# A change to a kernel

A Trainium2 kernel in raw Bass. Each change is traced through the code before it is run; then its result is given, and at the end why.

## The inputs

The reference program's inputs, by name, type and shape:

~~~text
x: float32 [4, 512, 256]
ctx_1024: float32 [4, 512, 256]
mask_Bx1x1xS2_if0: int32 [4, 1, 1, 512]
g_xattn: float32 [1]
g_ffn: float32 [1]
L0_xattn_wq: float32 [256, 256]
L0_xattn_bq: float32 [256]
L0_xattn_wk: float32 [256, 256]
L0_xattn_bk: float32 [256]
L0_xattn_wv: float32 [256, 256]
L0_xattn_bv: float32 [256]
L0_xattn_gqw: float32 [512, 1]
L0_xattn_gkw: float32 [512, 1]
L0_xattn_wo: float32 [256, 256]
L0_xattn_bo: float32 [256]
L0_ffn_Wq: float32 [256, 256]
L0_ffn_bq: float32 [256]
L0_ffn_Wk: float32 [256, 256]
L0_ffn_bk: float32 [256]
L0_ffn_Wv: float32 [256, 256]
L0_ffn_bv: float32 [256]
L0_ffn_Wo: float32 [256, 256]
L0_ffn_bo: float32 [256]
L0_ffn_router_w: float32 [256, 1]
L0_ffn_router_b: float32 [1]
L0_ffn_W1: float32 [4, 256, 1024]
L0_ffn_b1: float32 [4, 1024]
L0_ffn_W2: float32 [4, 1024, 256]
L0_ffn_b2: float32 [4, 256]
L0_ffn_ln1_g: float32 [256]
L0_ffn_ln1_b: float32 [256]
L0_ffn_ln2_g: float32 [256]
L0_ffn_ln2_b: float32 [256]
~~~

## The kernel

This version passes the check below. Parts that the changes do not touch are left out, as marked.

~~~python
import numpy as np
import concourse.bass as bass
from concourse import mybir
from contextlib import ExitStack
fp32 = mybir.dt.float32
fp32r = mybir.dt.float32r
int32 = mybir.dt.int32
uint32 = mybir.dt.uint32
ALU = mybir.AluOpType
ACT = mybir.ActivationFunctionType
AX = mybir.AxisListType
def gated_block_kernel(nc, x, ctx, g_xattn, g_ffn, wq, bq, wk, bk, wv, bv, gqw, gkw, wo, bo,
                       Wq, Bq, Wk, Bk, Wv, Bv, Wo, Bo, router_w, router_b, W1, b1, W2, b2,
                       ln1_g, ln1_b, ln2_g, ln2_b, out):
    B, S, D = x.shape
    H = 16
    DH = D // H
    E, _, F = W1.shape
    P = 128
    TT = S // P
    KD = D // P
    NT = B * TT
# ... lines 23 to 25 left out
    SCALE = DH ** -0.5
    G = 4
    HG = H // G
    SLOT = 256
    SA = SLOT // P
# ... lines 31 to 37 stand in the diff
    xf_dram = nc.dram_tensor("xf_dram", (NTOK, D), fp32, kind="Internal").ap()
    es = ExitStack()
    with es:
# ... lines 41 to 46 left out
        cols = sb("cols", [P, 5, KD])
        gqw_col = sb("gqw_col", [P, TT])
        gkw_row = sb("gkw_row", [P, S])
        rows_bc = sb("rows_bc", [P, 9, D])
        BO, BO2, BV, G1, B1, RW, G2, B2, GRW = range(9)
        b1_col = sb("b1_col", [P, E * NF])
        rb_col = sb("rb_col", [P, 1])
        gates = sb("gates", [P, 2])
        tg = sb("tg", [P, 2])
        mhalf = sb("mhalf", [P, TT])
        gsum = sb("gsum", [P, 4])
        bG = sb("bG", [P, 2 * KD])
        ident = sb("ident", [P, P])
        t_a = sb("t_a", [P, TT, D])
        t_r = sb("t_r", [P, TT, D])
        aT = sb("aT", [P, KD, S])
        t1 = sb("t1", [P, S])
# ... lines 64 to 66 left out
        gk = sb("gk", [P, KD])
        gkb = sb("gkb", [P, KD])
# ... lines 69 to 83 left out
        with ExitStack() as attention:
# ... lines 85 to 95 left out
            HL = att("HL", [P, 4, 2, S], fp32r)
            QS = att("QS", [P, H // 2, S], fp32r)
            KS = att("KS", [P, H // 2, S], fp32r)
            V1b = att("V1b", [P, TT, H, 2 * DH])
        V1 = (V1a, V1b)
        w_sb = {n: w_first[:, KD * i:KD * (i + 1), :] for i, n in enumerate(("wq", "wk", "wv", "wo"))}
        w_sb.update({n: w_second[:, KD * i:KD * (i + 1), :] for i, n in enumerate(("Wq", "Wk", "Wv", "Wo"))})
        C1 = oC[:, KD:2 * KD, :]
        xin, cin = xc[:, 0:TT, :], xc[:, TT:2 * TT, :]
        xT, cT = xcT[:, 0:KD, :], xcT[:, KD:2 * KD, :]
        oT = oC[:, 0:KD, :]
# ... lines 107 to 116 left out
        before = sb("before", [P, P])
# ... lines 118 to 138 left out
        pos_i, lo_i = sb("pos_i", [P, NT], int32), sb("lo_i", [P, NT], int32)
        out_rows = out.rearrange("b s d -> (b s) d")
# ... lines 141 to 150 stand in the diff
        rg_done, xg_done, csum_done, g4_done, gk_done, t1_done, o_done, xb_done, x1_done, src_done, res_done = sems(
            "rg_done xg_done csum_done g4_done gk_done t1_done o_done xb_done x1_done src_done res_done")
        xT_full, cT_full, gv_full, Q_full, V_full, Y_full, sT_full, qk_full, v_full, O_full, A_full = sems(
            "xT_full cT_full gv_full Q_full V_full Y_full sT_full qk_full v_full O_full A_full")
# ... lines 155 to 161 stand in the diff
            "w2_loaded route_step onehot_done counts_full ends_ready tok_id")
        slot_x_loaded, slot_x1_loaded, slot_ids, slot_free, xb_ready, slot_out, out_stored, slot_T, slot_xh, slot_xT_done = sems(
            "slot_x_loaded slot_x1_loaded slot_ids slot_free xb_ready slot_out out_stored slot_T slot_xh slot_xT_done")
        hot_done, ids_full, ids_ready = sems("hot_done ids_full ids_ready")
        hid_full, hid_done, hid_split, slot_mv, slot_ve, slot_rstd, z_step, y_full, y_free, w_high, w_split_dve, x0_ready, w_early, xg1_done, x1b_done, early_split, xf_last, ids0_ready = sems(
# ... lines 167 to 174 stand in the diff
        def pair_of(g, hh):
            return 2 * g + hh // 2, hh % 2
# ... lines 177 to 179 left out
            return slice(64 * c, 64 * c + n)
        UNITS = 16 * G
# ... lines 182 to 188 stand in the diff
        EVICT = {-91: ("cT", 0), -89: ("cT", 1), -88: ("xT", 0), -87: ("xT", 1), -49: ("sT", 0), -48: ("sT", 1),
# ... lines 190 to 203 stand in the diff
        FIRST_LAYERS = {14 + 14 * i: i for i in range(E * KD)}
        EARLY = [(w, part) for w in (0, 1, 3) for part in range(2)]
        SPLITS = {202 + 4 * i: i for i in range(2 * 3)}
        SECOND_LAYERS = {144 + 10 * i: i for i in range(2 * E)}
# ... lines 208 to 226 stand in the diff
            def load_weight(n, ap, s):
                sp.dma_start(w_sb[n][:, :, :], ap.rearrange("(k p) n -> p k n", p=P)).then_inc(s, 16)
            def load_batch(b):
                wait(sp, x1_stored, b * 16)
                wait(sp, src_done, b * TT)
# ... lines 232 to 257 stand in the diff
                sp.wait_ge(m_stored, b * 16 * G + 16 * (g + 1))
                for c in range(2):
# ... lines 260 to 277 stand in the diff
                for hh in range(HG):
                    for gg in range(2):
                        pair, c = pair_of(2 * t + gg, hh)
# ... lines 281 to 292 stand in the diff
                sp.dma_start(W1_sb[:, e * KD + k, :], W1[e, k * P:(k + 1) * P, :]).then_inc(w_early if e < 1 else w2_loaded, 16)
            def load_second(e, half):
                if e == 0 and half == 0:
                    for s, v in ((x1_stored, B * 16), (src_done, B * TT), (cT_full, B * 2), (t1_done, B * 2), (csum_done, B * 2),
                                 (Q_full, B * 2), (V_full, B * 2), (Y_full, B * 2)):
                        sp.wait_ge(s, v)
                    sp.dma_start(b1_col[:, :], b1.rearrange("e (f p) -> p (e f)", p=P), allow_slow_non_contiguous=True).then_inc(w2_loaded, 16)
                    sp.dma_start(b2_bc[:, :, :], b2.partition_broadcast(P)).then_inc(w2_loaded, 16)
                n = NF // 2
                sp.dma_start(W2_sb[e][:, half * n:(half + 1) * n, :], W2[e, half * n * P:(half + 1) * n * P, :].rearrange("(k p) d -> p k d", p=P)).then_inc(w_early if e < 2 else w2_loaded, 16)
            for u in range(BEGIN, END):
# ... lines 304 to 314 stand in the diff
                    load_first(FIRST_LAYERS[u] // KD, FIRST_LAYERS[u] % KD)
                if u in SECOND_LAYERS:
                    load_second(SECOND_LAYERS[u] // 2, SECOND_LAYERS[u] % 2)
            sp.wait_ge(xf_done, B * TT)
            sp.dma_start(xf_dram[(B - 1) * S:B * S, :].rearrange("(t p) d -> p t d", p=P), t_r[:, :, :]).then_inc(xf_last, 16)
        def pool_program(pool):
# ... lines 321 to 326 left out
            def rsqrt(b, l):
                steps[0] += 1
                pool.wait_ge(mv_done[l], b * TT + TT)
                nc.gpsimd.tensor_scalar(var_eps[:, :], mv[l][:, :, 1], EPS, None, ALU.add).then_inc(ve_done, 1)
# ... lines 331 to 333 left out
            def token_rows(dram, b):
                return dram[b * S:(b + 1) * S, :].rearrange("(t p) d -> p t d", p=P)
            def scale(b):
                rsqrt(b, 0)
                nc.gpsimd.tensor_tensor(rg[:, :], rstd[0][:, :], gqw_col[:, :], ALU.mult).then_inc(rg_done, 1)
# ... lines 339 to 350 stand in the diff
                pool.wait_ge(x1b_done, b * TT + TT)
                pool.dma_start(token_rows(x1_dram, b), xin[:, :, :]).then_inc(x1_stored, 16)
            def residual(b):
                pool.wait_ge(sT_full, b * 2 + 2)
                for t in range(TT):
                    nc.gpsimd.tensor_tensor(t_a[:, t, :], t_a[:, t, :], rows_bc[:, BO2, :], ALU.add).then_inc(res_done, 1)
                pool.wait_ge(res_done, b * TT + TT)
                pool.dma_start(token_rows(res_dram, b), t_a[:, :, :]).then_inc(res_stored, 16)
# ... lines 359 to 366 left out
            def ffn_input(b):
                for t in range(TT):
                    pool.wait_ge(xn_done, b * TT + t + 1)
                    nc.gpsimd.tensor_tensor(t_r[:, t, :], t_r[:, t, :], rows_bc[:, G1, :], ALU.mult).then_inc(xfm_done, 1)
                for t in range(TT):
                    pool.wait_ge(xfm_done, b * TT + t + 1)
                    nc.gpsimd.tensor_tensor(t_r[:, t, :], t_r[:, t, :], rows_bc[:, B1, :], ALU.add).then_inc(xf_done, 1)
                pool.wait_ge(xf_done, b * TT + TT)
                pool.dma_start(token_rows(xf_dram, b), t_r[:, :, :]).then_inc(xf_stored, 16)
                if b < B - 1:
                    pool.wait_ge(xf_stored, b * 16 + 16)
# ... lines 378 to 384 stand in the diff
            src_scale(0)
            store_x1(0)
            residual(0)
            def split_early(w, part):
                n = (KD, NF)[w % 2] // 2
                whole, high, low = [t[:, part * n:(part + 1) * n, :] for t in expert_weights(w)]
# ... lines 391 to 398 stand in the diff
            def routing_constants():
                pool.wait_ge(sc_full, END)
# ... lines 401 to 410 left out
            def normalised(b, g):
                pool.wait_ge(rec_done, b * G + g + 1)
                wait(pool, aT_done, b * 2 + g // 2)
                nc.gpsimd.tensor_tensor(an[:, :, g % 2, :], av_v[:, :, 0:DH], rec[:, :].unsqueeze(2).broadcast_to([P, S // 32, DH]), ALU.mult).then_inc(an_done, 1)
            for u in range(BEGIN, END + OVER):
                for b, what in at(GPSIMD, u):
# ... lines 417 to 428 left out
                    elif what == "ln2":
                        ffn_scale(b)
                    elif what == "xf":
                        ffn_input(b)
                if u in SPLITS:
                    split_early(*EARLY[SPLITS[u]])
            routing_constants()
# ... lines 436 to 445 stand in the diff
                elif task == "cT":
                    act.wait_ge(cT_full, b * 2 + i + 1)
                    nc.scalar.activation(cT[:, i, :], bank[:, :], ACT.Identity).then_inc(cT_done, 1)
                elif task == "sT":
                    act.wait_ge(sT_full, b * 2 + i + 1)
                    nc.scalar.activation(srcT[:, i, :], bank[:, :], ACT.Identity).then_inc(sT_done, 1)
# ... lines 452 to 458 stand in the diff
                act.wait_ge(sc_full, u + 1)
                if c == 0:
                    wait(act, pv_done, (n - 8) // 2 + 1)
# ... lines 462 to 467 stand in the diff
                for b, (task, i) in at(EVICT, u):
                    side_work(task, i, b)
            tail_act(act)
        def dve_program(dve):
            bn = [0]
            def stats_of(b, l, src, t):
                if t < TT:
                    bn[0] += 1
                    nc.vector.bn_stats(stats[:, t, :], src[:, t, :]).then_inc(bn_done, 1)
                if t == TT:
                    dve.wait_ge(bn_done, bn[0])
# ... lines 479 to 485 stand in the diff
                    if i == 0:
                        wait(dve, mv_done[1], b * TT)
                    stats_of(b, 0, xin, i)
                elif task == "scale":
                    if i == 0:
                        dve.wait_ge(rg_done, b + 1)
                        wait(dve, res_stored, b * 16)
# ... lines 493 to 498 stand in the diff
                                                   op0=ALU.mult, op1=ALU.add, accum_out=csum[:, i:i + 1]).then_inc(csum_done, 1)
                elif task == "gv":
                    dve.wait_ge(gv_full, b + 1)
                    nc.vector.tensor_tensor(g4[:, :], bank[:, 0:2 * KD], bG[:, :], ALU.add).then_inc(g4_done, 1)
                    dve.wait_ge(g4_done, b + 1)
# ... lines 504 to 519 stand in the diff
                    r = xin[:, 2 * i:2 * i + 2, :].rearrange("p t d -> p (t d)")
                    nc.vector.scalar_tensor_tensor(r, bank[:, :], tg[:, 0:1], r, ALU.mult, ALU.add).then_inc(x1_done, 1)
                elif task == "x1":
                    if i in (0, 2):
                        dve.wait_ge(x1_done, b * 2 + i // 2 + 1)
# ... lines 525 to 527 left out
                elif task == "src":
                    if i == 0:
                        dve.wait_ge(rstd_done[1], b + 1)
                    nc.vector.tensor_scalar(t_a[:, i, :], xin[:, i, :], mv[1][:, i, 0:1], rstd[1][:, i:i + 1], ALU.subtract, ALU.mult).then_inc(src_done, 1)
                elif task in "qk":
                    j = i + 2 * (task == "k")
                    dve.wait_ge(hi_done, b * 4 + j + 1)
                    nc.vector.scalar_tensor_tensor(HL[:, j, 1, :], bank[:, :], cols[:, 3 + j // 2, i:i + 1],
                                                   HL[:, j, 0, :].bitcast(fp32), ALU.add, ALU.subtract).then_inc(lo_done, 1)
                elif task == "v":
                    dve.wait_ge(v_full, b * 2 + i + 1)
                    nc.vector.tensor_tensor(V1[b % 2][:, 2 * i:2 * i + 2, :, 0:DH], bank[:, :].rearrange("p (t h d) -> p t h d", t=2, h=H),
                                            rows_bc[:, BV:BV + 1, :].rearrange("p o (h d) -> p o h d", h=H).broadcast_to([P, 2, H, DH]), ALU.add).then_inc(v_done, 1)
                elif task == "O":
# ... lines 542 to 544 left out
                    nc.vector.tensor_tensor(r, bank[:, :], r, ALU.add).then_inc(r_done, 1)
                elif task == "r":
                    if i in (0, 2):
                        dve.wait_ge(r_done, b * 2 + i // 2 + 1)
                    if i == 0:
                        dve.wait_ge(mv_done[1], min(b + 2, B) * TT)
# ... lines 551 to 557 stand in the diff
                    nc.vector.tensor_tensor_reduce(out=t1[:, 0:D], in0=t_r[:, i, :], in1=rows_bc[:, GRW, :], scale=1.0, scalar=0.0,
                                                   op0=ALU.mult, op1=ALU.add, accum_out=kb[:, i:i + 1]).then_inc(dot_done, 1)
# ... lines 560 to 564 left out
                elif task == "xn":
                    if i == 0:
                        dve.wait_ge(rstd_done[2], b + 1)
                    nc.vector.tensor_scalar(t_r[:, i, :], t_r[:, i, :], mv[2][:, i, 0:1], rstd[2][:, i:i + 1], ALU.subtract, ALU.mult).then_inc(xn_done, 1)
                elif task == "av":
                    dve.wait_ge(pv_done, b * 16 + 4 * i + 4)
                    wait(dve, an_done, b * G + i)
                    nc.vector.transpose(av[:, :], pv[:, :]).then_inc(av_done, 1)
                elif task == "rec":
                    dve.wait_ge(av_done, b * G + i + 1)
                    nc.vector.reciprocal(rec[:, :], av_v[:, :, DH]).then_inc(rec_done, 1)
                elif task == "aT":
                    dve.wait_ge(an_done, b * G + i + 1)
                    nc.vector.transpose(aT[:, i // 2, :], an[:, :, :, :].rearrange("p n g d -> p (n g d)")).then_inc(aT_done, 1)
            def row_maximum(m):
                g, u, chunk, c = maximum_of(m)
                to = 8 * u + 4 * c + chunk
                dve.wait_ge(A_full, m + 1)
                nc.vector.reduce_max(mx[:, to:to + 1], amax[m % 3][:, :], AX.X).then_inc(max_done, 1)
                if m % 16 == 15:
                    dve.wait_ge(max_done, m + 1)
                    nc.vector.tensor_scalar(mneg[:, 0:16], mx[:, :], -1.0, None, ALU.mult).then_inc(mneg_done, 1)
                    dve.wait_ge(mneg_done, 2 * g + 1)
                    nc.vector.scalar_tensor_tensor(mneg[:, 16:32], mx[:, :], -1.0, mneg[:, 0:16].bitcast(fp32), ALU.mult, ALU.subtract).then_inc(mneg_done, 1)
                    dve.wait_ge(mneg_done, 2 * g + 2)
                    wait(dve, m_stored, 16 * (g - 1))
                    nc.vector.transpose(mT[:, g % 2, :], mneg[:, :].bitcast(fp32)).then_inc(mT_done, 1)
            for t in range(TT + 1):
# ... lines 593 to 625 stand in the diff
                for b, tasks in at(VECTOR, u):
                    for task, i in tasks:
                        side_work(task, i, b)
            split_weights(dve, nc.vector, w_split_dve, (2,))
            side_work("O", 0, B - 1)
            side_work("r", 0, B - 1)
            side_work("r", 1, B - 1)
            side_work("O", 1, B - 1)
            for task, tiles in (("r", range(2, TT + 1)), ("dot", range(TT))):
                for t in tiles:
# ... lines 636 to 644 stand in the diff
                last = nc.tensor.matmul(bank[:, :], w[:, k, c * P:(c + 1) * P], src[:, k, :], start=(k == 0), stop=(k == KD - 1))
                if k == KD - 1:
                    last.then_inc(full, 1)
            def tokens_out(bank, w, j, src, tt, full):
                t = 2 * j + tt
                for k in range(KD):
                    last = nc.tensor.matmul(bank[:, tt * D:(tt + 1) * D], src[:, k, t * P:(t + 1) * P], w[:, k, :], start=(k == 0), stop=(k == KD - 1))
# ... lines 652 to 665 stand in the diff
                elif task == "gv":
                    pe.wait_ge(xT_done, b * 2 + 2)
                    pe.wait_ge(csum_done, b * 2 + 2)
                    for a, (w, s) in enumerate((("wq", xsum), ("wk", csum))):
                        for c in range(KD):
                            for k in range(KD):
                                last = nc.tensor.matmul(bank[:, a * KD + c:a * KD + c + 1], w_sb[w][:, k, c * P:(c + 1) * P], s[:, k:k + 1], start=(k == 0), stop=(k == KD - 1))
                    last.then_inc(gv_full, 1)
                elif task == "Q":
                    features_out(bank, w_sb["wq"], i, xT, half, Q_full)
                elif task == "V":
                    features_out(bank, w_sb["wv"], i, cT, half, V_full)
                elif task == "Y":
# ... lines 679 to 686 stand in the diff
                elif task == "v":
                    tokens_out(bank, w_sb["Wv"], i, srcT, half, v_full)
                elif task == "O":
                    pe.wait_ge(aT_done, b * 2 + 2)
                    tokens_out(bank, w_sb["Wo"], i, aT, half, O_full)
# ... lines 692 to 698 stand in the diff
            def score(u):
                g, kc, c = u // 16, u // 4 % 4, u % 2
                if u % 16 == 0:
                    pe.wait_ge(m_loaded[g % 2], 32 * (g // 2 + 1))
                wait(pe, exp_done, u - 1)
                rows, pair = rows_of(c, 50), 2 * (g % G) + u // 2 % 2
                nc.tensor.matmul(sc[c][:, :], KS[rows, pair, kc * P:(kc + 1) * P], QS[rows, pair, :], start=True, stop=True).then_inc(sc_full, 1)
            def weighted_values(r):
                b, g, kc = r // 16, r // 4, r % 4
                pe.wait_ge(exp_done, 4 * r + 4)
                if kc == 0:
                    if g % G == 0:
                        pe.wait_ge(v_done, b * 2 + 2)
                    wait(pe, av_done, g)
                for hh in range(HG):
                    pair, c = pair_of(g % G, hh)
                    last = nc.tensor.matmul(pv[32 * hh:32 * hh + 32, :], V1[b % 2][:, kc, 8 * c + pair, :],
                                            probs[:, (2 * r + hh // 2) % 8, c * 512:(c + 1) * 512], start=(kc == 0), stop=(kc == TT - 1))
# ... lines 717 to 728 stand in the diff
                if u % 2 == 0:
# ... lines 730 to 750 left out
        def expert_slots(eng):
            first = 0
            for e in range(E):
                end = eng.value_load(ends_i[0:1, e:e + 1], min_val=e + 1, max_val=MAXS - (E - 1 - e))
                yield e, first, end
                first = end
        LATE = (2, 4, 5, 6, 7)
        def split_weights(eng, ops, done, which):
            for w in which:
                whole, high, low = expert_weights(w)
                eng.wait_ge(w_high, LATE.index(w) + 1)
                ops.tensor_tensor(low, whole, high.bitcast(fp32), ALU.subtract).then_inc(done, 1)
        def tail_pool(pool):
            def load_rows(to, dram, at, s):
                for a in range(SA):
                    nc.gpsimd.indirect_dma_start(to[:, a, :], None, dram, bass.IndirectOffsetOnAxis(ap=at[:, a:a + 1], axis=0)).then_inc(s, 16)
            nc.gpsimd.iota(ids_now[:, :], [[0, SA]], base=PAD, channel_multiplier=0).then_inc(ids0_ready, 1)
            pool.wait_ge(x1_stored, B * 16)
            pool.wait_ge(xf_stored, (B - 1) * 16)
# ... lines 770 to 813 left out
        def tail_act(act):
            act.wait_ge(w2_loaded, W2_LOADS * 16)
            act.wait_ge(pv_done, B * 16)
# ... lines 817 to 819 left out
            act.wait_ge(res_stored, B * 16)
            act.wait_ge(ends_ready, 1)
            act.sem_inc(hid_done, 4)
            def x_high(n):
                act.wait_ge(slot_T, n + 1)
                nc.scalar.activation(slot_xT[:, 0, :, :].rearrange("p k n -> p (k n)"), side[0][:, :], ACT.Identity).then_inc(slot_xh, 1)
# ... lines 826 to 836 left out
        def tail_dve(dve):
            dve.wait_ge(keys_ready, B)
            dve.wait_ge(dot_done, B * (TT + 2))
            dve.wait_ge(bn_done, B * 3 * TT)
# ... lines 841 to 855 left out
            for t in range(TT):
                nc.vector.scalar_tensor_tensor(t_r[:, t, :], t_r[:, t, :], mv[2][:, t, 0:1], rows_bc[:, G1, :], ALU.subtract, ALU.mult).then_inc(xg1_done, 1)
            dve.wait_ge(counts_full, 1)
            count = pv[:, E * NT:2 * E * NT].rearrange("p (e t) -> p e t", e=E)
# ... lines 860 to 1036 left out
~~~

## The check

Each version is built for the chip and then run in the instruction-level simulator with its race detector on. The run must end, and the outputs must be finite and agree with the reference within bounds. A version can fail by a data race, a semaphore race, a deadlock, NaN or inf, wrong values, a read of memory that it has not written, or a refusal by the build. The simulator fills memory that was never written with NaN and refuses most reads of bytes that still belong to an earlier tile.

## Change 1, to the kernel above

~~~diff
--- before.py
+++ after.py
@@ -31,7 +31,6 @@
     MAXS = NTOK // SLOT + E - 1
     COLS = (MAXS + 1) * SA
     PAD = 2 * NTOK
-    qk_dram = nc.dram_tensor("qk_dram", (4, 2, P, S), fp32, kind="Internal").ap()
     m_dram = nc.dram_tensor("m_dram", (2, 32, 4, 32), fp32, kind="Internal").ap()
     x1_dram = nc.dram_tensor("x1_dram", (NTOK, D), fp32, kind="Internal").ap()
     res_dram = nc.dram_tensor("res_dram", (NTOK, D), fp32, kind="Internal").ap()
@@ -141,10 +140,13 @@
         amax = [psum(f"amax{i}", [P, 512]) for i in range(3)]
         sc, side = [[psum(f"{n}{i}", [P, 512]) for i in range(2)] for n in ("sc", "side")]
         pv = psum("pv", [P, 512])
+        BANKS = side + sc + amax + [pv]
         SEMS = {}
         def sems(names):
             return [SEMS.setdefault(n, sem(n)) for n in names.split()]
-        x_loaded, c_loaded, w_loaded, W_loaded, gates_loaded = sems("x_loaded c_loaded w_loaded W_loaded gates_loaded")
+        x_loaded, c_loaded, W_loaded, gates_loaded = sems("x_loaded c_loaded W_loaded gates_loaded")
+        wv_loaded, wq_loaded, wk_loaded, wo_loaded = sems("wv_loaded wq_loaded wk_loaded wo_loaded")
+        gqw_loaded, rows_s_loaded, cols_loaded, bo_loaded, rows_loaded, bo_ready = sems("gqw_loaded rows_s_loaded cols_loaded bo_loaded rows_loaded bo_ready")
         pool_ready, stack_ready, v1_ready, consts_ready, gates_ready = sems("pool_ready stack_ready v1_ready consts_ready gates_ready")
         bn_done, ve_done = sems("bn_done ve_done")
         mv_done, rstd_done = sems("mv_done0 mv_done1 mv_done2"), sems("rstd_done0 rstd_done1 rstd_done2")
@@ -155,7 +157,7 @@
         xT_done, cT_done, sT_done, hi_done, lo_done, v_done, max_done, mneg_done, mT_done = sems(
             "xT_done cT_done sT_done hi_done lo_done v_done max_done mneg_done mT_done")
         m_stored, x1_stored, res_stored, xf_stored, r_loaded = sems("m_stored x1_stored res_stored xf_stored r_loaded")
-        m_loaded, qk_stored, stack_loaded = sems("m_loaded0 m_loaded1"), sems("qk_stored0 qk_stored1 qk_stored2 qk_stored3"), sems("stack0 stack1 stack2 stack3")
+        m_loaded, stack_loaded = sems("m_loaded0 m_loaded1"), sems("stack0 stack1 stack2 stack3")
         sc_full, exp_done, pv_done, av_done, rec_done, an_done, aT_done = sems("sc_full exp_done pv_done av_done rec_done an_done aT_done")
         r_done, dot_done, xn_done, xfm_done, xf_done, keys_ready = sems("r_done dot_done xn_done xfm_done xf_done keys_ready")
         w2_loaded, route_step, onehot_done, counts_full, ends_ready, tok_id = sems(
@@ -167,8 +169,9 @@
             "hid_full hid_done hid_split slot_mv slot_ve slot_rstd z_step y_full y_free w_high w_split_dve x0_ready w_early xg1_done x1b_done early_split xf_last ids0_ready")
         av_v = av[:, :].rearrange("p (n d) -> p n d", d=32)
         pool_passed, dve_passed = sems("pool_passed dve_passed")
-        W_LOADS, W_LOADS2 = 2 + 5 + 8 + 1 + 4, 3 + 16
-        CONSTS = 12
+        W_LOADS2 = 3 + 16
+        EARLY_CONSTS, CONSTS = 6, 11
+        STACK = 24 * 16
         POOL_CONSTS = 6
         EARLY_LOADS, W2_LOADS = KD + 2 * 2, (E - 1) * KD + 2 * (E - 2) + 2
         TOK_CONSTS = 6
@@ -182,7 +185,7 @@
         AHEAD = 24
         PV_AFTER = 5
         BLOCKS = {-92: ("cT", 0, 0), -90: ("cT", 1, 0), -89: ("xT", 0, 0), -88: ("xT", 1, 0), -82: ("gv", 0, 0),
-                  -81: ("Q", 0, 0), -80: ("Q", 0, 1), -78: ("V", 0, 0), -77: ("V", 0, 1), -76: ("Q", 1, 0), -74: ("Q", 1, 1), -73: ("V", 1, 0), -72: ("V", 1, 1),
+                  -81: ("V", 0, 0), -80: ("V", 0, 1), -78: ("Q", 0, 0), -77: ("Q", 0, 1), -76: ("V", 1, 0), -74: ("V", 1, 1), -73: ("Q", 1, 0), -72: ("Q", 1, 1),
                   -68: ("Y", 0, 0), -66: ("Y", 0, 1), -65: ("Y", 1, 0), -64: ("Y", 1, 1), -50: ("sT", 0, 0), -49: ("sT", 1, 0),
                   -46: ("q", 0, 0), -45: ("q", 0, 1), -44: ("q", 1, 0), -42: ("q", 1, 1), -41: ("k", 0, 0), -40: ("k", 0, 1), -38: ("k", 1, 0), -37: ("k", 1, 1),
                   -36: ("v", 0, 0), -34: ("v", 0, 1), -33: ("v", 1, 0), -32: ("v", 1, 1), 72: ("O", 0, 0), 74: ("O", 0, 1), 75: ("O", 1, 0), 76: ("O", 1, 1)}
@@ -190,14 +193,13 @@
                  -44: ("q", 0), -41: ("q", 1), -39: ("k", 0), -36: ("k", 1)}
         VECTOR = {-103: (("x", 0),), -101: (("x", 1),), -100: (("x", 2),), -98: (("x", 3), ("x", TT)),
                   -93: (("scale", 0),), -92: (("scale", 1),), -91: (("scale", 2), ("scale", 3)), -88: (("cT", 0),), -86: (("cT", 1),), -81: (("gv", 0),),
-                  -79: (("Q", 0),), -76: (("V", 0),), -73: (("Q", 1),), -71: (("V", 1),), -65: (("Y", 0),), -64: (("x1", 0),), -62: (("x1", 1),),
+                  -79: (("V", 0),), -76: (("Q", 0),), -73: (("V", 1),), -71: (("Q", 1),), -65: (("Y", 0),), -64: (("x1", 0),), -62: (("x1", 1),),
                   -63: (("Y", 1),), -61: (("x1", 2),), -60: (("x1", 3), ("x1", TT)), -56: (("src", 0), ("src", 1)), -54: (("src", 2), ("src", 3)),
                   -43: (("q", 0),), -40: (("q", 1),), -38: (("k", 0),), -35: (("k", 1),), -33: (("v", 0),), -31: (("v", 1),),
                   75: (("O", 0),), 76: (("r", 0),), 77: (("O", 1),), 78: (("r", 1),), 79: (("r", 2),), 80: (("r", 3), ("r", TT)),
                   81: (("dot", 0),), 83: (("dot", 1),), 86: (("dot", 2),), 96: (("dot", 3),), 111: (("xn", 0), ("xn", 1)), 113: (("xn", 2), ("xn", 3))}
         VECTOR.update({16 * g + 18 + i: ((part, g),) for g in range(G) for i, part in ((0, "av"), (1, "rec")) + (((4, "aT"),) if g % 2 else ())})
-        QUEUE = {-117: ("load", 0), -42: ("store", 0), -39: ("store", 1), -37: ("store", 2), -34: ("store", 3),
-                 -31: ("stack", 0), -22: ("stack", 1), -10: ("stack", 2), 2: ("stack", 3)}
+        QUEUE = {-117: ("load", 0), -39: ("stack", (0, "q")), -34: ("stack", (0, "k")), -22: ("stack", (1,)), -6: ("stack", (2,)), 1: ("stack", (3,))}
         QUEUE.update({16 * g - 8: ("maxima", g) for g in range(G)})
         GPSIMD = {-98: "ln0", -90: "bias", -59: "ln1", -53: "x1", -47: "residual", 80: "ln2", 113: "xf"}
         GPSIMD.update({16 * g + 20: ("an", g) for g in range(G)})
@@ -208,19 +210,23 @@
         BEGIN = -54
         END = B * UNITS
         OVER = 7
-        FIRST_PART = [("cT", 0), ("cT", 1), ("xT", 0), ("xT", 1), ("gv", 0), ("Q", 0), ("V", 0), ("Q", 1), ("V", 1), ("Y", 0), ("Y", 1)]
-        LEAD = FIRST_PART + [("sT", 0), ("sT", 1), ("q", 0), ("q", 1), ("k", 0), ("k", 1), ("v", 0), ("v", 1)]
+        LEAD = [("cT", 0), ("cT", 1), ("V", 0), ("xT", 0), ("xT", 1), ("V", 1), ("gv", 0), ("Q", 0), ("Q", 1), ("Y", 0), ("Y", 1),
+                ("sT", 0), ("sT", 1), ("q", 0), ("q", 1), ("k", 0), ("k", 1), ("v", 0), ("v", 1)]
+        LEAD_BANK = {"cT": (0, 1), "V": (4, 5), "xT": (2, 3), "gv": (6,), "Q": (7, 0), "Y": (1, 2),
+                     "sT": (3, 4), "q": (5, 6), "k": (7, 2), "v": (0, 1)}
         def at(table, u):
             return [(b, table[u - b * UNITS]) for b in range(B) if u - b * UNITS in table and (b > 0 or u >= -8)]
-        def side_bank(task, i):
-            return 1 if task in ("gv", "V") else 0 if task == "Q" else i % 2
+        def bank_of(task, i, b):
+            if b == 0 and task in LEAD_BANK:
+                return LEAD_BANK[task][i]
+            return 1 if task in ("gv", "Q") else 0 if task == "V" else i % 2
         def wait(eng, s, value):
             if isinstance(value, int) and value <= 0:
                 return
             eng.wait_ge(s, value)
         def release(task, n, b):
             return {"xT": (xT_done, b * 2 + n + 1), "cT": (cT_done, b * 2 + n + 1), "gv": (g4_done, b + 1),
-                    "Q": (t1_done, b * 2 + n + 1), "V": (o_done, b * 2 + n + 1), "Y": (x1_done, b * 2 + n + 1),
+                    "Q": (o_done, b * 2 + n + 1), "V": (t1_done, b * 2 + n + 1), "Y": (x1_done, b * 2 + n + 1),
                     "sT": (sT_done, b * 2 + n + 1), "q": (lo_done, b * 4 + n + 1), "k": (lo_done, b * 4 + n + 3),
                     "v": (v_done, b * 2 + n + 1), "O": (r_done, b * 2 + n + 1)}[task]
         def sp_program(sp):
@@ -232,26 +238,19 @@
                 sp.dma_start(xin[:, :, :], x[b, :, :].rearrange("(t p) d -> p t d", p=P)).then_inc(x_loaded, 16)
                 wait(sp, cT_full, b * 2)
                 sp.dma_start(cin[:, :, :], ctx[b, :, :].rearrange("(t p) d -> p t d", p=P)).then_inc(c_loaded, 16)
-            def store_qk(b, j):
-                if j == 0:
-                    for g in range(G):
-                        wait(sp, stack_loaded[g], b * 192)
-                sp.wait_ge(lo_done, b * 4 + j + 1)
-                sp.dma_start(qk_dram[j, :, :, :].rearrange("h p n -> p h n"), HL[:, j, :, :].bitcast(fp32)).then_inc(qk_stored[j], 16)
+            def load_parts(eng, b, g, side_of, c):
+                to = (QS, KS)[side_of == "k"]
+                for i, part in enumerate(((0, 1, 0), (0, 0, 1))[side_of == "k"]):
+                    at = 64 * c + DH * i
+                    for r in range(2):
+                        eng.dma_start(to[at:at + DH, 2 * g + r, :].bitcast(fp32),
+                                      HL[32 * g + DH * r:32 * g + DH * r + DH, c + 2 * (side_of == "k"), part, :].bitcast(fp32)).then_inc(stack_loaded[g], 16)
             def load_stack(b, g, sides="qk"):
-                if g == 0:
-                    for j in range(2 if sides == "q" else 4):
-                        sp.wait_ge(qk_stored[j], b * 16 + 16)
+                sp.wait_ge(lo_done, b * 4 + (4 if "k" in sides else 2))
                 wait(sp, sc_full, (b - 1) * UNITS + 16 * (g + 1))
-                for c in range(2):
-                    for i, (qpart, kpart) in enumerate(((0, 0), (1, 0), (0, 1))):
-                        at = 64 * c + 16 * i
-                        if "q" in sides:
-                            sp.dma_start(QS[at:at + DH, 2 * g:2 * g + 2, :].bitcast(fp32), qk_dram[c, qpart, 32 * g:32 * g + 32, :].rearrange("(r d) n -> d r n", d=DH))\
-                                .then_inc(stack_loaded[g], 16)
-                        if "k" in sides:
-                            sp.dma_start(KS[at:at + DH, 2 * g:2 * g + 2, :].bitcast(fp32), qk_dram[2 + c, kpart, 32 * g:32 * g + 32, :].rearrange("(r d) n -> d r n", d=DH))\
-                                .then_inc(stack_loaded[g], 16)
+                for side_of in sides:
+                    for c in range(2):
+                        load_parts(sp, b, g, side_of, c)
             def move_maxima(b, g):
                 sp.wait_ge(mT_done, b * G + g + 1)
                 sp.dma_start(m_dram[g % 2, :, :, :].rearrange("y a i -> a y i"), mT[:, g % 2, :]).then_inc(m_stored, 16)
@@ -260,18 +259,15 @@
                     sp.dma_start(QS[64 * c + 48:64 * c + 50, 2 * g:2 * g + 2, :].bitcast(fp32),
                                  m_dram[g % 2, :, :, :].rearrange("(h u c k) a i -> c h u (k a i)", h=2, u=2, c=2)[c]).then_inc(m_loaded[g % 2], 16)
             load_batch(0)
-            sp.dma_start(gqw_col[:, :], gqw.rearrange("(t p) o -> p (t o)", p=P), allow_slow_non_contiguous=True).then_inc(gates_loaded, 16)
-            sp.dma_start(gates[:, 0:1], g_xattn.partition_broadcast(P)).then_inc(gates_loaded, 16)
-            sp.dma_start(gates[:, 1:2], g_ffn.partition_broadcast(P)).then_inc(gates_loaded, 16)
-            sp.dma_start(t1[:, :], gqw.rearrange("s o -> (s o)").partition_broadcast(P)).then_inc(w_loaded, 16)
-            sp.dma_start(gkw_row[:, :], gkw.rearrange("s o -> (s o)").partition_broadcast(P)).then_inc(w_loaded, 16)
+            sp.dma_start(gqw_col[:, :], gqw.rearrange("(t p) o -> p (t o)", p=P), allow_slow_non_contiguous=True).then_inc(gqw_loaded, 16)
+            sp.dma_start(t1[:, :], gqw.rearrange("s o -> (s o)").partition_broadcast(P)).then_inc(rows_s_loaded, 16)
+            sp.dma_start(gkw_row[:, :], gkw.rearrange("s o -> (s o)").partition_broadcast(P)).then_inc(rows_s_loaded, 16)
             for i, v in enumerate((bq, bk, bv, Bq, Bk)):
-                sp.dma_start(cols[:, i, :], v.rearrange("(k p) -> p k", p=P), allow_slow_non_contiguous=True).then_inc(w_loaded, 16)
-            for i, v in enumerate((bo, Bo, Bv, ln1_g, ln1_b, router_w.rearrange("d o -> (d o)"), ln2_g, ln2_b)):
-                sp.dma_start(rows_bc[:, i, :], v.partition_broadcast(P)).then_inc(w_loaded, 16)
-            sp.dma_start(rb_col[:, :], router_b.partition_broadcast(P)).then_inc(w_loaded, 16)
-            for n, ap in (("wq", wq), ("wk", wk), ("wv", wv), ("wo", wo)):
-                load_weight(n, ap, w_loaded)
+                sp.dma_start(cols[:, i, :], v.rearrange("(k p) -> p k", p=P), allow_slow_non_contiguous=True).then_inc(cols_loaded, 16)
+            sp.dma_start(rows_bc[:, BO, :], bo.partition_broadcast(P)).then_inc(bo_loaded, 16)
+            for i, v in ((BO2, Bo), (BV, Bv), (G1, ln1_g), (B1, ln1_b), (RW, router_w.rearrange("d o -> (d o)")), (G2, ln2_g), (B2, ln2_b)):
+                sp.dma_start(rows_bc[:, i, :], v.partition_broadcast(P)).then_inc(rows_loaded, 16)
+            sp.dma_start(rb_col[:, :], router_b.partition_broadcast(P)).then_inc(rows_loaded, 16)
             for n, ap in (("Wq", Wq), ("Wk", Wk), ("Wv", Wv)):
                 load_weight(n, ap, W_loaded)
             for t in range(2):
@@ -281,12 +277,11 @@
                         h = 8 * c + pair
                         r = 32 * hh + 16 * gg
                         sp.dma_start(w_sb["Wo"][r:r + DH, t, :], Wo[h * DH:(h + 1) * DH, :]).then_inc(W_loaded, 16)
+            for side_of, c in (("q", 0), ("q", 1), ("k", 0)):
+                sp.wait_ge(lo_done, 1 + c + 2 * (side_of == "k"))
+                sp.wait_ge(stack_ready, 1)
+                load_parts(sp, 0, 0, side_of, c)
             load_batch(1)
-            for side_of, js in (("q", (0, 1)), ("k", (2, 3))):
-                for j in js:
-                    store_qk(0, j)
-                sp.wait_ge(stack_ready, 1)
-                load_stack(0, 0, side_of)
             for g in range(1, G):
                 load_stack(0, g)
             def load_first(e, k):
@@ -304,11 +299,9 @@
                 for b, (what, i) in at(QUEUE, u):
                     if what == "load" and b > 1:
                         load_batch(b)
-                    elif what == "store":
-                        store_qk(b, i)
                     elif what == "stack":
                         if b > 0:
-                            load_stack(b, i)
+                            load_stack(b, *i)
                     elif what == "maxima":
                         move_maxima(b, i)
                 if u in FIRST_LAYERS:
@@ -339,12 +332,15 @@
             def bias(b):
                 pool.wait_ge(xg_done, b * TT + TT)
                 if b == 0:
-                    pool.wait_ge(consts_ready, CONSTS)
+                    pool.wait_ge(bo_ready, 1)
                 for t in range(TT):
                     nc.gpsimd.tensor_tensor(xin[:, t, :], xin[:, t, :], rows_bc[:, BO, :], ALU.add).then_inc(xb_done, 1)
             def src_scale(b):
                 rsqrt(b, 1)
             def store_x1(b):
+                if b == 0:
+                    pool.wait_ge(consts_ready, CONSTS)
+                    pool.wait_ge(src_done, TT)
                 for t in range(TT):
                     pool.wait_ge(src_done, b * TT + t + 1)
                     nc.gpsimd.tensor_tensor(xin[:, t, :], xin[:, t, :], rows_bc[:, B2, :], ALU.add).then_inc(x1b_done, 1)
@@ -378,7 +374,7 @@
                     load_residual(b + 1)
             nc.gpsimd.memset(KS[:, :, :].bitcast(fp32), 1.0).then_inc(stack_ready, 1)
             pool.wait_ge(stack_ready, 1)
-            pool.wait_ge(gates_loaded, 48)
+            pool.wait_ge(gqw_loaded, 16)
             pool.wait_ge(pool_ready, 3)
             scale(0)
             bias(0)
@@ -391,8 +387,8 @@
                 if (w, part) == EARLY[0][:2]:
                     pool.wait_ge(w_early, EARLY_LOADS * 16)
                     pool.wait_ge(pv_done, (B - 1) * 16)
-                    for j in range(4):
-                        pool.wait_ge(qk_stored[j], B * 16)
+                    for g in range(G):
+                        pool.wait_ge(stack_loaded[g], B * STACK)
                 nc.gpsimd.tensor_copy(high, whole).then_inc(early_split, 1)
                 pool.wait_ge(early_split, 2 * EARLY.index((w, part)) + 1)
                 nc.gpsimd.tensor_tensor(low, whole, high.bitcast(fp32), ALU.subtract).then_inc(early_split, 1)
@@ -436,10 +432,14 @@
             ffn_scale(B - 1)
             tail_pool(pool)
         def act_program(act):
-            act.wait_ge(gates_loaded, 48)
+            for n, ap, s in (("wv", wv, wv_loaded), ("wq", wq, wq_loaded), ("wk", wk, wk_loaded), ("wo", wo, wo_loaded)):
+                act.dma_start(w_sb[n][:, :, :], ap.rearrange("(k p) n -> p k n", p=P)).then_inc(s, 16)
+            act.dma_start(gates[:, 0:1], g_xattn.partition_broadcast(P)).then_inc(gates_loaded, 16)
+            act.dma_start(gates[:, 1:2], g_ffn.partition_broadcast(P)).then_inc(gates_loaded, 16)
+            act.wait_ge(gates_loaded, 32)
             nc.scalar.activation(tg[:, :], gates[:, :], ACT.Tanh).then_inc(gates_ready, 1)
             def side_work(task, i, b):
-                bank = side[side_bank(task, i)]
+                bank = BANKS[bank_of(task, i, b)]
                 if task == "xT":
                     act.wait_ge(xT_full, b * 2 + i + 1)
                     nc.scalar.activation(xT[:, i, :], bank[:, :], ACT.Identity, accum_out=xsum[:, i:i + 1]).then_inc(xT_done, 1)
@@ -452,7 +452,10 @@
                 elif task in "qk":
                     j = i + 2 * (task == "k")
                     act.wait_ge(qk_full, b * 4 + j + 1)
-                    wait(act, qk_stored[j], b * 16)
+                    for g in range(G):
+                        wait(act, stack_loaded[g], b * STACK)
+                    if b == 0 and j == 0:
+                        act.wait_ge(cols_loaded, 5 * 16)
                     nc.scalar.activation(HL[:, j, 0, :], bank[:, :], ACT.Identity, bias=cols[:, 3 + j // 2, i:i + 1]).then_inc(hi_done, 1)
             def probabilities(u):
                 n, c = u // 2, u % 2
@@ -462,6 +465,11 @@
                 nc.scalar.activation(probs[:, n % 8, c * 512:(c + 1) * 512], sc[c][:, :], ACT.Exp, scale=SCALE).then_inc(exp_done, 1)
             for task, i in LEAD:
                 side_work(task, i, 0)
+            act.wait_ge(lo_done, 4)
+            act.wait_ge(stack_ready, 1)
+            for i, part in enumerate((0, 0, 1)):
+                for r in range(2):
+                    act.dma_start(KS[64 + DH * i:64 + DH * i + DH, r, :].bitcast(fp32), HL[DH * r:DH * r + DH, 3, part, :].bitcast(fp32)).then_inc(stack_loaded[0], 16)
             for u in range(BEGIN, END):
                 if u >= 0:
                     probabilities(u)
@@ -479,7 +487,7 @@
                     for t in range(TT):
                         nc.vector.bn_aggr(mv[l][:, t, :], stats[:, t, :]).then_inc(mv_done[l], 1)
             def side_work(task, i, b):
-                bank = side[side_bank(task, i)]
+                bank = BANKS[bank_of(task, i, b)]
                 if task == "x":
                     if i == 0:
                         dve.wait_ge(x_loaded, b * 16 + 16)
@@ -493,6 +501,8 @@
                     nc.vector.tensor_scalar(t_a[:, i, :], xin[:, i, :], mv[0][:, i, 0:1], rg[:, i:i + 1], ALU.subtract, ALU.mult).then_inc(xg_done, 1)
                 elif task == "cT":
                     dve.wait_ge(cT_done, b * 2 + i + 1)
+                    if b == 0:
+                        dve.wait_ge(consts_ready, EARLY_CONSTS)
                     wait(dve, dot_done, (b - 2) * (TT + 2))
                     wait(dve, csum_done, b * 2 + i)
                     nc.vector.tensor_tensor_reduce(out=t1[:, :], in0=cT[:, i, :], in1=gkw_row[:, :], scale=1.0, scalar=0.0,
@@ -504,16 +514,15 @@
                     nc.vector.tensor_tensor(gk[:, :], g4[:, 0:KD], g4[:, KD:2 * KD], ALU.mult).then_inc(gk_done, 1)
                     dve.wait_ge(gk_done, b * 2 + 1)
                     nc.vector.tensor_tensor(gkb[:, :], gk[:, :], cols[:, 2, :], ALU.mult).then_inc(gk_done, 1)
+                elif task == "V":
+                    dve.wait_ge(V_full, b * 2 + i + 1)
+                    dve.wait_ge(gk_done, b * 2 + 2)
+                    wait(dve, Y_full, b * 2)
+                    nc.vector.scalar_tensor_tensor(oT[:, i, :], bank[:, :], gk[:, i:i + 1], C1[:, i, :], ALU.mult, ALU.add).then_inc(t1_done, 1)
                 elif task == "Q":
                     dve.wait_ge(Q_full, b * 2 + i + 1)
-                    dve.wait_ge(gk_done, b * 2 + 2)
-                    wait(dve, csum_done, b * 2 + 2)
-                    wait(dve, o_done, b * 2 + i)
-                    nc.vector.scalar_tensor_tensor(t1[:, :], bank[:, :], gkb[:, i:i + 1], C1[:, i, :], ALU.add, ALU.add).then_inc(t1_done, 1)
-                elif task == "V":
-                    dve.wait_ge(V_full, b * 2 + i + 1)
                     dve.wait_ge(t1_done, b * 2 + i + 1)
-                    nc.vector.scalar_tensor_tensor(oT[:, i, :], bank[:, :], gk[:, i:i + 1], t1[:, :], ALU.mult, ALU.add).then_inc(o_done, 1)
+                    nc.vector.scalar_tensor_tensor(oT[:, i, :], bank[:, :], gkb[:, i:i + 1], oT[:, i, :], ALU.add, ALU.add).then_inc(o_done, 1)
                 elif task == "Y":
                     dve.wait_ge(Y_full, b * 2 + i + 1)
                     dve.wait_ge(xb_done, b * TT + 2 * i + 2)
@@ -551,7 +560,8 @@
                     stats_of(b, 2, t_r, i)
                 elif task == "dot":
                     if i == 0:
-                        dve.wait_ge(o_done, min(b + 3, B) * 2)
+                        dve.wait_ge(csum_done, min(b + 3, B) * 2)
+                        dve.wait_ge(consts_ready, CONSTS)
                         wait(dve, dot_done, b * (TT + 2))
                     else:
                         dve.wait_ge(dot_done, b * (TT + 2) + i)
@@ -593,33 +603,45 @@
                 side_work("x", t, 0)
             for t in range(TT):
                 side_work("scale", t, 0)
-            dve.wait_ge(w_loaded, W_LOADS * 16)
-            dve.wait_ge(gates_ready, 1)
-            for row, g in ((BO, 0), (G2, 1), (B2, 1)):
-                nc.vector.tensor_scalar(rows_bc[:, row, :], rows_bc[:, row, :], tg[:, g:g + 1], None, ALU.mult).then_inc(consts_ready, 1)
+            dve.wait_ge(rows_s_loaded, 32)
+            dve.wait_ge(cols_loaded, 5 * 16)
             nc.vector.reduce_sum(gsum[:, 0:1], t1[:, :], AX.X).then_inc(consts_ready, 1)
             nc.vector.reduce_sum(gsum[:, 1:2], gkw_row[:, :], AX.X).then_inc(consts_ready, 1)
             for c in range(KD):
                 nc.vector.tensor_scalar(C1[:, c, :], t1[:, :], cols[:, 0, c:c + 1], None, ALU.mult).then_inc(consts_ready, 1)
-            nc.vector.tensor_tensor(rows_bc[:, GRW, :], rows_bc[:, G1, :], rows_bc[:, RW, :], ALU.mult).then_inc(consts_ready, 1)
-            dve.wait_ge(consts_ready, 8)
+            dve.wait_ge(consts_ready, 2)
             for i in range(2):
                 nc.vector.tensor_scalar(bG[:, KD * i:KD * (i + 1)], cols[:, i, :], gsum[:, i:i + 1], None, ALU.mult).then_inc(consts_ready, 1)
-            nc.vector.reduce_sum(gsum[:, 2:3], rows_bc[:, GRW, :], AX.X).then_inc(consts_ready, 1)
-            nc.vector.tensor_tensor_reduce(out=t1[:, 0:D], in0=rows_bc[:, B1, :], in1=rows_bc[:, RW, :], scale=1.0, scalar=rb_col[:, 0:1],
-                                           op0=ALU.mult, op1=ALU.add, accum_out=gsum[:, 3:4]).then_inc(consts_ready, 1)
-            dve.wait_ge(consts_ready, CONSTS)
-            for task, i in LEAD:
-                if task == "gv":
-                    for v in V1:
-                        nc.vector.memset(v[:, :, :, DH:2 * DH], 1.0).then_inc(v1_ready, 1)
-                if task not in ("xT", "sT"):
-                    side_work(task, i, 0)
-                if (task, i) == ("Y", 1):
-                    for t in range(TT + 1):
-                        side_work("x1", t, 0)
-                    for t in range(TT):
-                        side_work("src", t, 0)
+            def later_constants():
+                dve.wait_ge(rows_loaded, 8 * 16)
+                for row in (G2, B2):
+                    nc.vector.tensor_scalar(rows_bc[:, row, :], rows_bc[:, row, :], tg[:, 1:2], None, ALU.mult).then_inc(consts_ready, 1)
+                nc.vector.tensor_tensor(rows_bc[:, GRW, :], rows_bc[:, G1, :], rows_bc[:, RW, :], ALU.mult).then_inc(consts_ready, 1)
+                dve.wait_ge(consts_ready, EARLY_CONSTS + 3)
+                nc.vector.reduce_sum(gsum[:, 2:3], rows_bc[:, GRW, :], AX.X).then_inc(consts_ready, 1)
+                dve.wait_ge(csum_done, 2)
+                nc.vector.tensor_tensor_reduce(out=t1[:, 0:D], in0=rows_bc[:, B1, :], in1=rows_bc[:, RW, :], scale=1.0, scalar=rb_col[:, 0:1],
+                                               op0=ALU.mult, op1=ALU.add, accum_out=gsum[:, 3:4]).then_inc(consts_ready, 1)
+            side_work("cT", 0, 0)
+            side_work("cT", 1, 0)
+            dve.wait_ge(gates_ready, 1)
+            dve.wait_ge(bo_loaded, 16)
+            nc.vector.tensor_scalar(rows_bc[:, BO, :], rows_bc[:, BO, :], tg[:, 0:1], None, ALU.mult).then_inc(bo_ready, 1)
+            for task, i in (("gv", 0), ("V", 0), ("V", 1), ("Q", 0), ("Q", 1)):
+                side_work(task, i, 0)
+            later_constants()
+            side_work("Y", 0, 0)
+            for t in range(2):
+                side_work("x1", t, 0)
+            side_work("Y", 1, 0)
+            for t in range(2, TT + 1):
+                side_work("x1", t, 0)
+            for t in range(TT):
+                side_work("src", t, 0)
+            for v in V1:
+                nc.vector.memset(v[:, :, :, DH:2 * DH], 1.0).then_inc(v1_ready, 1)
+            for task, i in LEAD[LEAD.index(("q", 0)):]:
+                side_work(task, i, 0)
             for u in range(BEGIN, END + OVER):
                 if 0 <= u + AHEAD < END:
                     row_maximum(u + AHEAD)
@@ -636,9 +658,11 @@
                     side_work(task, t, B - 1)
             tail_dve(dve)
         def pe_program(pe):
-            before_side = [None, None]
-            def transposes(bank, src, c, full):
+            last_use = [None] * len(BANKS)
+            def transposes(bank, src, c, full, ready=None, b=0):
                 for t in range(TT):
+                    if ready is not None and c == 0:
+                        pe.wait_ge(ready, t + 1 + b * TT)
                     last = nc.tensor.transpose(bank[:, t * P:(t + 1) * P], src[:, t, c * P:(c + 1) * P], ident[:, :])
                 last.then_inc(full, 1)
             def features_out(bank, w, c, src, k, full):
@@ -652,14 +676,14 @@
                 if tt == 1:
                     last.then_inc(full, 1)
             def side_work(task, i, half, b):
-                bank = side[side_bank(task, i)]
+                bank = BANKS[bank_of(task, i, b)]
                 if half == 0:
-                    if before_side[side_bank(task, i)]:
-                        wait(pe, *before_side[side_bank(task, i)])
-                    before_side[side_bank(task, i)] = release(task, i, b)
+                    n = bank_of(task, i, b)
+                    if last_use[n]:
+                        pe.wait_ge(*last_use[n])
+                    last_use[n] = release(task, i, b)
                 if task == "xT":
-                    pe.wait_ge(xg_done, b * TT + TT)
-                    transposes(bank, t_a, i, xT_full)
+                    transposes(bank, t_a, i, xT_full, xg_done, b)
                 elif task == "cT":
                     pe.wait_ge(c_loaded, b * 16 + 16)
                     transposes(bank, cin, i, cT_full)
@@ -679,8 +703,7 @@
                     pe.wait_ge(o_done, b * 2 + 2)
                     tokens_out(bank, w_sb["wo"], i, oT, half, Y_full)
                 elif task == "sT":
-                    pe.wait_ge(src_done, b * TT + TT)
-                    transposes(bank, t_a, i, sT_full)
+                    transposes(bank, t_a, i, sT_full, src_done, b)
                 elif task in "qk":
                     pe.wait_ge(sT_done, b * 2 + 2)
                     features_out(bank, w_sb["W" + task], i, srcT, half, qk_full)
@@ -692,7 +715,7 @@
             def score_for_maxima(m):
                 g, u, chunk, c = maximum_of(m)
                 if m % 16 == 0:
-                    pe.wait_ge(stack_loaded[g % G], g // G * 192 + 192)
+                    pe.wait_ge(stack_loaded[g % G], g // G * STACK + STACK)
                 wait(pe, max_done, m - 2)
                 rows, pair = rows_of(c, 48), 2 * (g % G) + u
                 nc.tensor.matmul(amax[m % 3][:, :], QS[rows, pair, chunk * P:(chunk + 1) * P], KS[rows, pair, :], start=True, stop=True).then_inc(A_full, 1)
@@ -717,12 +740,13 @@
                 last.then_inc(pv_done, 1)
             pe.wait_ge(pool_ready, 3)
             for task, i in LEAD:
-                if task == "gv":
-                    pe.wait_ge(consts_ready, CONSTS)
-                if (task, i) == ("sT", 0):
-                    pe.wait_ge(W_loaded, W_LOADS2 * 16)
+                for first, s, count in ((("V", 0), wv_loaded, 16), (("gv", 0), wk_loaded, 16), (("gv", 0), wq_loaded, 16), (("Y", 0), wo_loaded, 16), (("sT", 0), W_loaded, W_LOADS2 * 16)):
+                    if (task, i) == first:
+                        pe.wait_ge(s, count)
                 for half in range(1 if task in ("cT", "xT", "gv", "sT") else 2):
                     side_work(task, i, half, 0)
+            for n in range(len(side), len(BANKS)):
+                pe.wait_ge(*last_use[n])
             pe.wait_ge(stack_ready, 1)
             pe.wait_ge(v1_ready, 2)
             for u in range(BEGIN, END + OVER):
~~~

### Trace

1. The hunks in order.
- `qk_dram` goes.
- `BANKS` names eight PSUM banks: side 0-1, sc 2-3, amax 4-6, pv 7.
- `w_loaded` splits into per-weight and per-constant semaphores; `qk_stored` goes.
- `EARLY_CONSTS, CONSTS = 6, 11`; `STACK = 24 * 16`.
- `BLOCKS`, `VECTOR`, `QUEUE`: V goes before Q; stack loads replace the stores.
- `LEAD` gets a new order with `LEAD_BANK`; `release` swaps the semaphores of Q and V.
- SP: `load_parts` copies HL to QS/KS directly.
- Pool: `bo_ready`, `CONSTS` in `store_x1`, `gqw_loaded`, `stack_loaded` in `split_early`.
- ACT: weight and gate DMAs, six KS DMAs, waits before HL is rewritten.
- DVE: early and later constants; V writes oT, Q adds to it; new lead sequence.
- PE: `last_use`, per-tile transpose waits, new weight waits.

2. Load counts. `gates_loaded` gets two DMAs and is waited at 32. `rows_s_loaded` gets 32, `cols_loaded` 5*16 = 80. `rows_loaded` gets 7 rows plus `rb_col`, 8*16 = 128, matching `8 * 16`. Each of `wv`, `wq`, `wk` and `wo` has one DMA and a wait of 16. All agree.

3. Constants. Early: two sums, KD = 2 `C1` columns, two `bG`, so 6. Later: G2, B2, GRW, then two more, so 5 and a total of 11. GRW is increment 9, which `EARLY_CONSTS + 3` awaits before the sum. `bG` waits for 2, and the first two increments on the strict-FIFO VectorE are the sums.

4. Stack copies. `load_parts` makes 3*2 = 6 DMAs, so four calls per group give 24 and 384 increments. For batch 0, group 0, SP makes three calls (18) and ACT makes the six for `k`, c = 1: source j = 3, parts 0,0,1, rows `64 + DH*i`. This equals what `load_parts(…, "k", 1)` would do. Is HL rewritten under a DMA? For b = 1, ACT waits on all four `stack_loaded[g]` at 384. Batch 1's q DMAs wait `lo_done` 6, so they cannot have supplied those 384. QS/KS are protected by `wait(sp, sc_full, (b - 1) * UNITS + 16 * (g + 1))`.

5. Could the bank rotation reuse a bank early?
- cT 0,1; V 4,5; xT 2,3; gv 6; Q 7,0. Q1 on bank 0 waits `cT_done` 1.
- Y 1,2 wait `cT_done` 2 and `xT_done` 1. sT 3,4 wait `xT_done` 2 and `t1_done` 1.
- q 5,6 wait `t1_done` 2 and `g4_done` 1. k 7,2 wait `o_done` 1 and `x1_done` 2.
- v 0,1 wait `o_done` 2 and `x1_done` 1.

The closing loop `pe.wait_ge(*last_use[n])` covers banks 2 to 7 before the main loop uses them. The banks are safe. These waits guard only PSUM, however, not the SBUF operands of the matmuls.

6. DVE arithmetic. Old: t1 = Q + gkb + C1, then V*gk + t1. New: oT = V*gk + C1, then (Q + gkb) + oT. The sum is the same. Q waits `t1_done`, which orders its read of oT; Y waits `o_done` at b*2 + 2. For b = 1, V waits `Y_full` 2 before overwriting oT.

7. Does t1 stay ordered? `later_constants` waits `csum_done` 2 before writing t1. `dot` now waits `csum_done` at min(b+3, B)*2; cT(b+2) runs at 64b+40 and 64b+42, before dot at 64b+81, so the count is reachable. The cT of batch 1 writes t1 after DVE has waited on `x1_done`, which a later VectorE instruction than the constant's raises; that closes the pair on a FIFO engine.

8. Operands on PE in the new lead, with b = 0. `cT` 0: wait `c_loaded` 16, four transposes into bank 0, `cT_full` 1. `cT` 1: the same wait, bank 1, `cT_full` 2. Third entry `("V", 0)`: the loop waits `wv_loaded` 16, and `side_work` finds `last_use[4]` None, so no wait there. The branch is only `features_out(bank, w_sb["wv"], i, cT, half, V_full)`, whose body issues `matmul(bank[:, :], w[:, k, …], src[:, k, :])` with src = cT, without a wait.

9. Who writes cT? ACT: `act.wait_ge(cT_full, b * 2 + i + 1)`, then `activation(cT[:, i, :], bank[:, :], …).then_inc(cT_done, 1)`. Does any PE wait before V0 imply `cT_done`? PE has waited only `pool_ready` 3, `c_loaded` 16 and `wv_loaded` 16. `wv_loaded` comes from a DMA issued at the start of `act_program`, before any activation, so it says nothing of cT. The first PE wait on `cT_done` itself is Q1's bank 0 wait, much later. Nothing orders the write before the read.

10. Was this ordered before? The old `FIRST_PART` placed `gv` before Q and V. `gv` waits `xT_done` 2 and `csum_done` 2; the latter follows DVE's `cT_done` 2. Moving V0 (and V1) ahead of `gv` drops that cover in batch 0. Of xT0 and xT1, which sit between V0 and V1, xT0 waits `xg_done` but not `cT_done`, and xT1 has no wait of its own; `xg_done` comes from DVE's scale work, which precedes its cT work. V1 is therefore exposed as well.

11. Timing of V0. Half k = 1 reads `cT[:, 1, :]`, which ACT begins to write only after the PE's last cT transpose. The Trainium skill's ScalarE LUT page puts an ACTIVATE with immediate operands at 186 ns + 0.833 N, about 610 ns at N = 512. If `wv` has arrived, the read can even precede the first write and meet unwritten bytes. Whether it does depends on the DMA timing; the missing order does not.

12. Batches 1 and later: `BLOCKS` keeps `gv` at -82 ahead of V at -81, so V is covered there. Q0 and Q1 follow `gv` in the lead too, so xT is covered. `bias` waits `bo_ready` for BO, and `store_x1` waits `CONSTS` before reading B2. Both close.

13. Weighing: the pair ACT write of cT against PE read in `("V", 0)` is unordered on every schedule, and V1 repeats it. Reading unwritten cT is a timing-dependent consequence of the same gap and ranks second; NaN on the way would be the third face of it. The forecast is a data race on cT in SBUF.

Verdict before the run: it fails with a data race (chance of passing: 5 in 100).

### Result

The version read memory that it had not written, or went out of bounds.

~~~text
RuntimeError: Attempt to read data for sbuf tensor xcT (id: 50) accessed memory that's uninitialized
~~~

## Trying a fix

Steps 8 to 11 found it. `cT` is `xcT[:, KD:2 * KD, :]`, the tensor the message names; "id: 50" belongs to that line too. The V matmuls must await ACT's second `cT_done` of their batch. A wait in the branch covers V0 and V1.

~~~diff
--- before.py
+++ after.py
@@ -699,4 +699,5 @@
                     features_out(bank, w_sb["wq"], i, xT, half, Q_full)
                 elif task == "V":
+                    pe.wait_ge(cT_done, b * 2 + 2)
                     features_out(bank, w_sb["wv"], i, cT, half, V_full)
                 elif task == "Y":
~~~

ACT raises `cT_done` to 2 after `cT_full` 2, which the PE signals before V0, so the wait is reachable and orders both halves of `cT` before every V matmul. V keeps its place ahead of `gv`. In later batches `gv` already implies the count through `csum_done`. The other lead operands have printed waits. What remains is a fault that the early stop hid, in the reordered constants, the stack copies or left-out lines. Chance of passing: 80 in 100.

The patched version passed the check.

The pass confirms that the missing order in the lead was what stopped the run; the patched version was not run on a chip. The patch cures the fault, as each V task reads both halves of `cT` and now waits for both writes. In later batches the wait repeats what `gv` implies. `("Q", 0)` still takes its order on `xT` from `gv` and would need its own wait if moved ahead of it.

## Why change 1 failed

The deciding rule is that engines run independently and are ordered across each other only by semaphores, as the Trainium skill's architecture overview states. In the kernel before, `("gv", 0)` stood ahead of V in `FIRST_PART`, and its `pe.wait_ge(csum_done, b * 2 + 2)` covered V as well. A chip would be harmed too: the matmul could take stale SBUF contents, with nothing reported.

The trace in hindsight. Steps 8 to 10 find the real cause. The forecast went wrong in step 13. Step 11 says "Whether it does depends on the DMA timing" and stops there, and step 13 ranks the unwritten read "second" behind the race, without weighing the order and sizes of the loads that the code gives.

`wv` is the first DMA of `act_program`, while `cin` is the second large load on the SP queue, after `xin`. The printed shapes point to D = 256 and S = 512, which makes `wv` 256 KiB and `cin` 512 KiB in fp32. `wv_loaded` is thus likely met before `c_loaded`. V0 then directly follows the transposes, and its first matmul reads `cT[:, 0, :]`, which ACT need not have begun to write. No printed line writes the `cT` half of `xcT` earlier in batch 0, so an early read finds unwritten bytes, which stop the run at once.

The recounts of steps 2 to 5 hold: 80, 128, 6 + 5 = 11, 24 × 16 = 384, and the bank releases.

To carry over. When a start-up order is changed, list the waits that the moved task inherited from tasks formerly ahead of it. If the unordered read is of a buffer's first contents and the writer starts only after the reader's previous instruction, the unwritten-memory refusal is likely to come before a race report, unless another wait holds the reader long enough.
